# A change to a kernel

A Trainium2 kernel in raw Bass. Each change is traced through the code before it is run; then its result is given, and at the end why.

## The inputs

From the reference program:

~~~python
kernel_name = 'mk_xattn_ffn_d2_seqx_r2_41bdc3'
~~~

The reference program's inputs, by name, type and shape:

~~~text
x: float32 [8, 512, 512]
ctx_1024: float32 [8, 512, 512]
L0_xattn_Wq: float32 [512, 512]
L0_xattn_bq: float32 [512]
L0_xattn_Wk: float32 [512, 512]
L0_xattn_bk: float32 [512]
L0_xattn_Wv: float32 [512, 512]
L0_xattn_bv: float32 [512]
L0_xattn_Wo: float32 [512, 512]
L0_xattn_bo: float32 [512]
L0_ffn_Wc: float32 [512, 32, 4]
L0_ffn_bc: float32 [32, 4]
L0_ffn_W1: float32 [32, 4, 512, 32]
L0_ffn_b1: float32 [32, 4, 32]
L0_ffn_W2: float32 [32, 4, 512, 32]
L0_ffn_b2: float32 [32, 4, 512]
L1_xattn_igate_kernel: float32 [1536, 8]
L1_xattn_igate_bias: float32 [8]
L1_xattn_fgate_kernel: float32 [1536, 8]
L1_xattn_fgate_bias: float32 [8]
L1_ffn_W1: float32 [2048, 512]
L1_ffn_b1: float32 [2048]
L1_ffn_W2: float32 [512, 2048]
L1_ffn_b2: float32 [512]
~~~

## The kernel

This version passes the check below. Parts that the changes do not touch are left out, as marked.

~~~python
import concourse.bass as bass
from concourse import mybir
from contextlib import ExitStack
F32 = mybir.dt.float32
# ... lines 5 to 10 stand in the diff
P = 128
B, S, D = 8, 512, 512
T = S // P
C = D // P
LN_EPS = 1e-5
H0, DH0 = 16, 32
EXP, SETS, F = 32, 4, 32
ES = EXP * SETS
TG = EXP
GB = S // TG
G = B * GB
H1, DH1 = 8, 64
HID = 2048
HC = HID // P
QB = 127.0
ROUND = 12582912.0
# ... lines 27 to 42 left out
class Banks:
    def __init__(self, ctx, sems, nc, name, n, jobs, before=0):
        self.n = n
        self.before = [len(range(k, before, n)) for k in range(n)]
# ... lines 47 to 49 left out
        self.free = [sems.make(f"{name}_free{k}") for k in range(n)]
    def bank(self, j):
        return self.t[j % self.n]
    def base(self, b, j):
        return 0 if b is None else b * self.per[j % self.n] + self.before[j % self.n]
    def wait_free(self, eng, b, j):
        eng.wait_ge(self.free[j % self.n], self.base(b, j) + (j // self.n + 1))
    def wait_full(self, eng, b, j):
        eng.wait_ge(self.full[j % self.n], self.base(b, j) + (j // self.n + 1))
    def wait_read(self, eng, b, j):
        eng.wait_ge(self.free[j % self.n], self.base(b, j) + (j // self.n + 2))
    def give_ahead(self, eng):
        for k in range(self.n):
            eng.sem_inc(self.free[k], 1)
class Chain:
    def __init__(self, eng, sem, b, per, before=0):
        self.eng, self.sem, self.b, self.per, self.before, self.n = eng, sem, b, per, before, 0
    def step(self, ins, apart=False):
        self.n += 1
        ins.then_inc(self.sem, 1)
        self.eng.wait_ge(self.sem, self.b * self.per + (self.before + self.n))
        if apart:
            self.n += 1
            self.eng.sem_inc(self.sem, 1)
    def close(self):
        assert self.n == self.per, (self.n, self.per)
def make_identity(nc, pool, sem, ident):
    nc.gpsimd.memset(ident[:, :], 0.0).then_inc(sem, 1)
    pool.wait_ge(sem, 1)
    nc.gpsimd.affine_select(out=ident[:, :], in_=ident[:, :], compare_op=ALU.not_equal, fill=1.0,
                            base=0, pattern=[[-1, P]], channel_multiplier=1).then_inc(sem, 1)
class Ring(Banks):
    def wait_free(self, eng, base, j):
        eng.wait_ge(self.free[j % self.n], base + (j // self.n + 1))
    def wait_full(self, eng, base, j):
        eng.wait_ge(self.full[j % self.n], base + (j // self.n + 1))
    def wait_read(self, eng, base, j):
        eng.wait_ge(self.free[j % self.n], base + (j // self.n + 2))
ROOT_STEPS = 12
def inverse_root(nc, step, dst, src, eps, value, square, parts=range(4)):
    if 0 in parts:
        step(nc.vector.tensor_scalar(value, src, eps, None, ALU.add))
        step(nc.vector.tensor_scalar(dst.bitcast(I32), value.bitcast(I32), 1, None, ALU.logical_shift_right))
        step(nc.vector.tensor_scalar(dst.bitcast(I32), dst.bitcast(I32), -1, 0x5F3759DF, ALU.mult, ALU.add))
    for _ in [k for k in parts if k > 0]:
        step(nc.vector.tensor_tensor(square, dst, dst, ALU.mult))
        step(nc.vector.scalar_tensor_tensor(square, square, -0.5, value, ALU.mult, ALU.mult))
        step(nc.vector.scalar_tensor_tensor(dst, square, 1.5, dst, ALU.add, ALU.mult))
class Norm:
    def __init__(self, ctx, sems, nc, name):
        self.nc = nc
        sb = lambda n, shape: ctx.enter_context(nc.sbuf_tensor(f"{name}_{n}", shape, F32))
# ... lines 102 to 106 left out
        chain.step(last, apart=True)
        for t in range(T):
            last = self.nc.vector.bn_aggr(self.mv[:, t, :], self.stats[:, t, :])
        chain.step(last, apart=True)
    def scale(self, chain, parts=range(4)):
        inverse_root(self.nc, chain.step, self.rstd[:, :], self.mv[:, :, 1], LN_EPS, self.value[:, :], self.square[:, :], parts)
    def tile_result(self, src, dst, t):
        return self.nc.vector.tensor_scalar(dst[:, t, :], src[:, t, :], self.mv[:, t, 0:1], self.rstd[:, t:t + 1],
                                            ALU.subtract, ALU.mult)
# ... lines 116 to 123 left out
def attention_phase(nc, sems, A, scratch, pool_stack_in):
    ctx = ExitStack()
    sb = lambda name, shape, dt=F32: ctx.enter_context(nc.sbuf_tensor("a_" + name, shape, dt))
# ... lines 127 to 174 left out
    with ctx:
# ... lines 176 to 184 left out
        xn, xn1 = sb("xn", [P, T, D]), sb("xn1", [P, T, D])
# ... lines 186 to 233 left out
        with nc.Block() as block:
            def probs_out(copy, eng, U):
                turn.wait_full(eng, 0, entries["P", U])
                copy(probT[:, U // HM % 2, U % HM, :, :],
                     turn.bank(entries["P", U])[:, :].rearrange("p (k q) -> p k q", k=T)).then_inc(turn.free[entries["P", U] % 2], 1)
# ... lines 239 to 293 left out
            def _(act):
# ... lines 295 to 305 left out
                def turned(kind, b, n):
# ... lines 307 to 323 left out
                    nc.scalar.copy(dst, src).then_inc(turn.free[j % 2], 1)
                def product_out(kind, b, n):
# ... lines 326 to 330 left out
                    if kind == "V":
                        nc.scalar.copy(v[:, b % 2, n, :], src).then_inc(work.free[j % 2], 1)
                    else:
                        if b or n:
                            wait_stack(act, kind, b * GROUPS + n - 1)
                        nc.scalar.activation(parts[kind][:, 0, :], src, ACT.Identity,
                                             bias={"K": bk, "Q": bq}[kind][:, n:n + 1]).then_inc(hi_ready, 1)
                def exponentials(U):
# ... lines 339 to 342 left out
                    nc.scalar.activation(prob[:, U % 4, :], score.bank(U)[:, :], ACT.Exp, bias=negmax[:, u:u + 1],
                                         accum_out=sums[:, head_of(U), tile_of(U):tile_of(U) + 1]).then_inc(score.free[U % 3], 1)
# ... lines 345 to 362 left out
                for g in range(STEPS):
# ... lines 364 to 366 left out
                    if 1 <= g <= ALL and g % 2 == 1:
                        probs_out(nc.scalar.copy, act, g - 1)
# ... lines 369 to 388 left out
            def _(dve):
                dve.wait_ge(tie_ready, 1)
                nc.vector.tensor_scalar(tie[:, :], tie_i[:, :], 1e-6 / (TG - 1), None, ALU.mult).then_inc(tie_ready, 1)
                dve.wait_ge(tie_ready, 2)
                chain = Chain(dve, dve_chain, 0, 0)
                def low(kind, b, n):
                    j = jobs[kind, b, n]
                    dve.wait_ge(hi_ready, b * (2 * GROUPS) + (2 * n + (kind == "Q") + 1))
                    nc.vector.scalar_tensor_tensor(parts[kind][:, 1, :], work.bank(j)[:, :], {"K": bk, "Q": bq}[kind][:, n:n + 1],
                                                   parts[kind][:, 0, :].bitcast(F32), ALU.add, ALU.subtract).then_inc(work.free[j % 2], 1)
# ... lines 399 to 410 left out
                def scale_mixed(M):
# ... lines 412 to 414 left out
                    nc.vector.tensor_tensor(attnT[:, b % 2, m, :], mix.bank(M)[:, :], rsumT[:, :], ALU.mult).then_inc(mix.free[0], 1)
                def add_residual(b, t):
# ... lines 417 to 420 left out
                    nc.vector.tensor_tensor(x1[:, t, :], work.bank(j)[:, :], x1[:, t, :], ALU.add).then_inc(work.free[j % 2], 1)
                    work.wait_read(dve, 0, j)
                    return norm1.tile_stats(x1, t)
                def choose(b):
# ... lines 425 to 428 left out
                    nc.vector.scalar_tensor_tensor(
                        logit[:, :, :], work.bank(j)[:, :].rearrange("p (g t) -> p g t", g=GB), bc[:, 0:1],
                        tie[:, :].unsqueeze(1).to_broadcast([P, GB, TG]), ALU.add, ALU.add).then_inc(work.free[j % 2], 1)
# ... lines 432 to 437 left out
                norm0.on_vector(dve, chain, xs, xn).then_inc(xn_ready, 1)
                dve.wait_ge(xn_ready, 1)
                dve.sem_inc(xs_read, 1)
                low("K", 0, 0)
                low("Q", 0, 0)
                maximum(0)
                for g in range(STEPS):
# ... lines 445 to 449 left out
                    if g > 0:
                        for job in product_ended[g - 2]:
                            if job[0] in ("K", "Q"):
                                low(*job)
# ... lines 454 to 466 left out
                    if b + 1 < B:
# ... lines 468 to 475 left out
                        if RESULT_AT <= u < RESULT_AT + T:
                            last = norm0.tile_result(xs, xn, u - RESULT_AT)
# ... lines 478 to 496 left out
            def _(pe):
# ... lines 498 to 535 left out
                def turn_tiles(kind, b, n):
# ... lines 537 to 548 left out
                    src_of = {"CT": lambda t: cs[:, t, cols], "XT": lambda t: xn[:, t, cols], "NT": lambda t: xn1[:, t, cols],
# ... lines 550 to 617 left out
def experts_phase(nc, sems, A, scratch):
    ctx = ExitStack()
    sb = lambda name, shape, dt=F32: ctx.enter_context(nc.sbuf_tensor("b_" + name, shape, dt))
# ... lines 621 to 623 left out
    XH = EXP // HALVES
    NE = 4
# ... lines 626 to 630 left out
    with ctx:
# ... lines 632 to 635 left out
        xn, perm = sb("xn", [P, T, D]), sb("perm", [P, T, ES])
# ... lines 637 to 662 left out
        with nc.Block() as block:
            @block.sync
            def _(sp):
# ... lines 666 to 668 left out
                def load_tokens(n, b):
                    for t in range(T):
                        sp.wait_ge(tile_read[t], n + 1)
                        sp.sem_inc(sp_parted, 1)
                        sp.dma_start(xn[:, t, :], tok(scratch["xn1"])[b * T + t]).then_inc(xn_in[t], 16)
# ... lines 674 to 698 left out
            def _(pool):
# ... lines 700 to 710 left out
                nc.gpsimd.affine_select(out=mask[:, :], in_=mask[:, :], compare_op=ALU.is_ge, fill=0.0, base=0,
                                        pattern=[[-TG, GT]], channel_multiplier=1).then_inc(mask_ready, 1)
                pool.wait_ge(mask_ready, 2)
                nc.gpsimd.affine_select(out=mask[:, :], in_=mask[:, :], compare_op=ALU.is_ge, fill=0.0, base=TG - 1,
                                        pattern=[[TG, GT]], channel_multiplier=-1).then_inc(mask_ready, 1)
                pool.wait_ge(mask_ready, 3)
                with pool.Fori(0, HALVES) as h:
                    with pool.Fori(0, B) as b:
                        for t in range(T):
                            pool.wait_ge(perm_in[t], (h * B + b) * 16 + 16)
                            nc.gpsimd.tensor_tensor(blocks[:, t], perm[:, t, bass.ds(h * EH, EH)].unsqueeze(2).to_broadcast([P, EH, GT]),
                                                    mask[:, :].unsqueeze(1).to_broadcast([P, EH, GT]), ALU.mult).then_inc(blocks_ready, 1)
# ... lines 723 to 729 left out
            def _(pe):
# ... lines 731 to 735 left out
                with pe.Fori(0, HALVES) as h:
                    with pe.Fori(0, B) as b:
                        for t in range(T):
                            pe.wait_ge(xn_in[t], (h * B + b) * 16 + 16)
                            pe.wait_ge(blocks_ready, (h * B + b) * T + (t + 1))
                            xc = xn[:, t, :].rearrange("p (q c) -> p c q", c=C)
# ... lines 742 to 781 left out
            def out_of_gather(eng, copy, h, b, t, half, sems=()):
# ... lines 783 to 786 left out
                copy(chosen[:, 2 * half:2 * half + 2, :, bass.ds((b * T + t) * GT, GT)],
                     work.bank(j)[:, :].rearrange("p (c e g) -> p c e g", c=2, e=EH)).then_inc(work.free[j % 4], 1)
            def out_of_second(eng, copy, h, e, s):
# ... lines 790 to 792 left out
                copy(res[:, e % 2, s, :], work.bank(s)[:, :]).then_inc(work.free[s], 1)
            @block.scalar
            def _(act):
                act.wait_ge(b1_ready, 1)
                nc.scalar.copy(b1c[:, :], aux.bank(0)[:, 0:EXP]).then_inc(b1_ready, 1)
                act.wait_ge(b1_ready, 2)
                w2_d = A["L0_ffn_W2"].rearrange("(h e) s (p c) f -> h e p s (c f)", h=HALVES, c=C)
                with act.Fori(0, HALVES) as h:
# ... lines 801 to 806 left out
                    with act.Fori(0, B) as b:
                        for t in range(T):
                            out_of_gather(act, nc.scalar.copy, h, b, t, 0)
                    for j in range(GROUPS + 1):
                        if j >= 1:
                            for e in range((j - 1) * NE, j * NE):
                                if e + 2 < XH:
                                    load_w2(e + 2)
                                for s in (0, 2):
                                    out_of_second(act, nc.scalar.copy, h, e, s)
                        if j < GROUPS:
                            aux.wait_full(act, h * AUX, j)
                            act.sem_inc(w1_read, 1)
                            for e in range(NE):
                                last = nc.scalar.activation(inner[:, j % 2, e, :], aux.bank(j)[:, e * G:(e + 1) * G], ACT.Relu,
                                                            bias=b1c[:, bass.ds(h * XH + (j * NE + e), 1)])
                            last.then_inc(aux.free[j % 2], 1)
            @block.vector
            def _(dve):
                with dve.Fori(0, HALVES) as h:
# ... lines 827 to 829 left out
                    def out_of_turn(e):
# ... lines 831 to 833 left out
                        nc.vector.tensor_copy(w2T[:, e % 2, :].rearrange("q (p c) -> q c p", c=C),
                                              wt.bank(e)[:, :].rearrange("q (c p) -> q c p", c=C)).then_inc(wt.free[e % 2], 1)
# ... lines 836 to 844 left out
def tail_phase(nc, sems, A, scratch, out):
    ctx = ExitStack()
    sb = lambda name, shape, dt=F32: ctx.enter_context(nc.sbuf_tensor("c_" + name, shape, dt))
# ... lines 848 to 852 left out
    DV = DH1 + 1
# ... lines 854 to 856 left out
    PACK = 8
    XQ_JOBS, HT_JOBS, UP_JOBS = T * C // PACK, HC // PACK, HID // 512
    PIECES, W_JOBS = 2 * HID * D // (P * HID), HID // P // PACK
    PW = PIECES // 2
    NX = 3
    PERIOD = (("XQ", 0, -1), ("SCO", 0, 0), ("UP", 0, -1), ("W", 0, 0), ("ST", 0, 0), ("SC", 0, 1),
              ("SCO", 1, 0), ("W", 1, 0), ("MIX", 0, 0), ("UP", 1, -1), ("W", 2, 0), ("ST", 1, 0), ("SC", 1, 1),
              ("SCO", 2, 0), ("W", 3, 0), ("MIX", 1, 0), ("HT", 0, -1), ("DN", 0, -1), ("ST", 2, 0), ("SC", 2, 1),
              ("SCO", 3, 0), ("W", 4, 0), ("MIX", 2, 0), ("SC", 3, 1), ("UP", 2, -1), ("W", 5, 0), ("ST", 3, 0),
              ("HT", 1, -1), ("DN", 1, -1), ("MIX", 3, 0), ("XT", 0, 1), ("W", 6, 0), ("UP", 3, -1), ("G", 0, 1), ("W", 7, 0),
              ("HT", 2, -1), ("DN", 2, -1), ("ROWS", 0, 1), ("HT", 3, -1), ("DN", 3, -1))
    BANKS_OF = {"SCO": ("work", 2), "ST": ("work", 1), "XT": ("work", C), "G": ("work", 1), "ROWS": ("work", 1),
                "MIX": ("mix", 2), "SC": ("mix", 1), "XQ": ("ff", XQ_JOBS), "UP": ("ff", UP_JOBS), "HT": ("ff", HT_JOBS),
                "DN": ("ff", 1), "W": ("ff", W_JOBS), "TOTAL": ("ff", 1)}
    def items(p):
        made = [(kind, p + off, n) for kind, n, off in PERIOD if 0 <= p + off < B and (kind != "W" or p == 0)]
        return made + ([("TOTAL", 0, 0)] if p < 0 else [])
    job, count = {}, {"work": 0, "mix": 0, "ff": 0}
    for p in range(-1, B + 1):
        for kind, m, n in items(p):
            ring, banks = BANKS_OF[kind]
            job[kind, m, n] = count[ring]
            count[ring] += banks
    with ctx:
        ident, identb = sb("ident", [P, P]), sb("identb", [P, P], BF16)
        b2e = sb("b2e", [P, D])
        gk, gkv = sb("gk", [P, 3 * C, GM]), sb("gkv", [P, C, GM])
        gb = sb("gb", [P, 1])
# ... lines 885 to 890 stand in the diff
        x = sb("x", [P, NX, T, D])
        permT = sb("permT", [P, S])
        res = sb("res", [P, 2, GT, D])
        v = sb("v", [P, T, PAIRS, 2 * DH1 + 2])
        xn = sb("xn", [P, T, D])
        xT, cT = sb("xT", [P, C, S]), sb("cT", [P, C, S])
        gate_rows = sb("gate_rows", [H1, 4, S])
        later_rows = sb("later_rows", [H1, 2, LATER, P])
        aL = sb("aL", [P, 2, T, H1])
        ew = sb("ew", [P, LATER, H1])
        floor = sb("floor", [P, T, H1])
        negm = sb("negm", [P, 4, S])
        decay = sb("decay", [P, 4, S])
        gbc = sb("gbc", [P, 2, LATER * P])
        xg = sb("xg", [P, 2, LATER * P])
        ks = sb("ks", [P, 2, LATER, 2 * DH1])
        state = sb("state", [P, 2, LATER, DV])
        hraw = sb("hraw", [P, T, PAIRS, 2 * DH1 + 2])
# ... lines 909 to 914 left out
        xscale, xr, xdeq = sb("xscale", [P, T]), sb("xr", [P, T]), sb("xdeq", [P, 2, T])
        xq, xqT = sb("xq", [P, T, D], BF16), sb("xqT", [P, C, S], BF16)
        hid = sb("hid", [P, 2, HID])
        hscale, hr, hdeq = sb("hscale", [P, T]), sb("hr", [P, T]), sb("hdeq", [P, T])
        hq, hqT = sb("hq", [P, HID], BF16), sb("hqT", [P, HC, P], BF16)
        work = Ring(ctx, sems, nc, "c_work", 3, 3)
        ff = Ring(ctx, sems, nc, "c_ff", 3, 3)
        mix = Ring(ctx, sems, nc, "c_mix", 2, 2)
        const_in, const, filled, gk_zeroed = sem("const_in"), sem("const"), sem("filled"), sem("gk_zeroed")
# ... lines 924 to 939 left out
        scaled, x3_added, nmr_ready = sem("scaled"), sem("x3_added"), [sem(f"nmr_ready{k}") for k in range(2)]
        xh_ready, xr_ready, xround_ready, xq_ready, bias_added = (
            sem(n) for n in ("xh_ready", "xr_ready", "xround_ready", "xq_ready", "bias_added"))
        hid_ready, gelu_ready, hscale_ready, hround_ready, hq_ready = (
            sem(n) for n in ("hid_ready", "gelu_ready", "hscale_ready", "hround_ready", "hq_ready"))
        y_ready, y_stored = sem("y_ready"), sem("y_stored")
        w_in = [sem(f"w_in{k}") for k in range(2)]
        w_summed, w_total, rscale_ready = sem("w_summed"), sem("w_total"), sem("rscale_ready")
        w_scaled, w_taken, w_copied = sem("w_scaled"), sem("w_taken"), sem("w_copied")
        dve_chain, act_chain, pool_chain = sem("dve_chain"), sem("act_chain"), sem("pool_chain")
        identb_ready, gkv_ready = sem("identb_ready"), sem("gkv_ready")
        pe_parted, pool_parted, sp_parted, dve_parted, act_parted = (
            sem(n) for n in ("pe_parted", "pool_parted", "sp_parted", "dve_parted", "act_parted"))
        N_CONST = 5
# ... lines 954 to 959 stand in the diff
            ring.wait_full(eng, 0, job[kind, m, n] + k)
        def wait_read(eng, kind, m, n, k=0):
            ring = {"work": work, "mix": mix, "ff": ff}[BANKS_OF[kind][0]]
            ring.wait_read(eng, 0, job[kind, m, n] + k)
        with nc.Block() as block:
            @block.sync
            def _(sp):
                sp.wait_ge(gk_zeroed, 1)
                for k, name in enumerate(("igate", "fgate")):
                    sp.dma_start(gk[:, :, k * FG:k * FG + H1], A[f"L1_xattn_{name}_kernel"].rearrange("(c p) h -> p c h", p=P)
                                 ).then_inc(const_in, 16)
                    sp.dma_start(gb[k * FG:k * FG + H1, :], A[f"L1_xattn_{name}_bias"].rearrange("(h o) -> h o", o=1)
                                 ).then_inc(const_in, 16)
                sp.dma_start(b2e[:, :], A["L0_ffn_b2"].rearrange("e s d -> (e s) d")).then_inc(const_in, 16)
# ... lines 974 to 987 left out
                def load_v(m):
# ... lines 989 to 992 left out
                    for t in range(T):
                        sp.dma_start(v[:, t, :, 1:1 + 2 * DH1], ctx_pairs[m, t]).then_inc(v_in, 16)
# ... lines 995 to 1010 left out
                def load_g(m, p):
# ... lines 1012 to 1016 left out
                    for k in range(2):
                        sp.dma_start(gbc[half(k), p % 2, :], scratch["g"][m, 2 * p + k].partition_broadcast(DH1)).then_inc(g_in[p % 2], 16)
# ... lines 1019 to 1067 left out
                        store_y(f, 1)
                    if n < B:
                        load_v(n)
                    if f >= 0:
                        store_y(f, 2)
                    if n < B:
                        rows_out(n)
                    if f >= 0:
                        store_y(f, 3)
                    if n + 1 < B:
                        load_x(n + 1)
                sp.wait_ge(y_stored, B * T * 16)
            @block.gpsimd
            def _(pool):
                nc.gpsimd.memset(gk[:, :, :], 0.0).then_inc(gk_zeroed, 1)
# ... lines 1083 to 1089 stand in the diff
                    pool.wait_ge(seed_ready[k], m + 1)
                    for n in range(3):
                        chain.step(nc.gpsimd.tensor_tensor(sq, dst, dst, ALU.mult))
                        chain.step(nc.gpsimd.tensor_tensor(sq, sq, val, ALU.mult))
                        chain.step(nc.gpsimd.tensor_scalar(sq, sq, -0.5, 1.5, ALU.mult, ALU.add))
                        chain.step(nc.gpsimd.tensor_tensor(dst, dst, sq, ALU.mult))
                    pool.sem_inc(root_ready[k], 1)
                def norm_root(k, m):
                    newton(k, m, value[k][:, :], root[k][:, :], rstd[k][:, :])
                def pair_inputs(m, p):
                    for h in (2 * p, 2 * p + 1):
                        pool.wait_ge(m_in[h % 4], (m * (H1 // 4) + h // 4 + 1) * 16)
                        if h == 0:
                            pool.wait_ge(aL_ready, m + 1)
                        diag = negm[:, h % 4, :].rearrange("p (t i) -> p t i", t=T)
                        nc.gpsimd.tensor_tensor(diag, diag, aL[:, 0, :, h].unsqueeze(2).to_broadcast([P, T, P]), ALU.add).then_inc(shifted, 1)
                        pool.wait_ge(shifted, m * H1 + h + 1)
                        nc.gpsimd.affine_select(out=diag, in_=diag, compare_op=ALU.is_ge, fill=MASKED, base=0,
# ... lines 1108 to 1113 left out
                    nc.gpsimd.tensor_tensor(ks[:, p % 2, :, :].rearrange("p c (k d) -> p c k d", k=2),
                                            values_of(v)[:, 0:LATER, p, :].rearrange("p c (k d) -> p c k d", k=2),
                                            ew[:, :, 2 * p:2 * p + 2].unsqueeze(3).to_broadcast([P, LATER, 2, DH1]), ALU.mult).then_inc(ks_ready, 1)
# ... lines 1117 to 1122 left out
                    nc.gpsimd.tensor_tensor(xg[:, p % 2, :], xT[:, p, P:S], gbc[:, p % 2, :], ALU.mult).then_inc(xg_ready, 1)
# ... lines 1124 to 1134 left out
                norm_root(0, 0)
                pair_inputs(0, 0)
                pair_inputs(0, 1)
                for m in range(B):
                    pair_inputs(m, 2)
                    pair_inputs(m, 3)
                    if m + 1 < B:
                        norm_root(0, m + 1)
                    newton(2, m, f4[:, :], f5[:, :], f3[:, :])
                    add_heads(m)
                    norm_root(1, m)
                    add_bias(m)
                    if m + 1 < B:
                        pair_inputs(m + 1, 0)
# ... lines 1149 to 1155 stand in the diff
                def pair_decay(m, p):
                    for h in (2 * p, 2 * p + 1):
                        i = m * H1 + h
                        act.wait_ge(masked, i + 1)
                        if i >= 4:
                            wait_full(act, "MIX", (i - 4) // H1, (i - 4) % H1 // 2, h % 2)
                        nc.scalar.activation(decay[:, h % 4, :], negm[:, h % 4, :], ACT.Exp).then_inc(decay_ready, 1)
                def pair_out(m, p):
                    if p == 0 and m > 0:
                        act.wait_ge(x3_added, m * T)
                    for k in range(2):
                        j = job["MIX", m, p] + k
                        mix.wait_full(act, 0, j)
                        nc.scalar.copy(head_of(hraw, 2 * p + k), mix.bank(j)[:, 0:T * DV].rearrange("p (t d) -> p t d", t=T)
                                       ).then_inc(mix.free[j % 2], 1)
# ... lines 1171 to 1175 left out
                    for t in range(T):
                        if m * T + t >= 2:
                            act.wait_ge(square_read, m * T + t - 1)
                        nc.scalar.activation(square[:, t % 2, :].rearrange("p (a d) -> p a d", a=PAIRS), values_of(hraw)[:, t],
                                             ACT.Square).then_inc(square_ready, 1)
                def normalize(k, m):
                    act.wait_ge(nmr_ready[k], m + 1)
                    if k == 0 and m > 0:
                        act.wait_ge(xq_ready, m - 1)
                    if k == 1 and m + 1 < B:
                        wait_full(act, "XT", m + 1, 0, C - 1)
                    for t in range(T):
                        nc.scalar.activation(xn[:, t, :], x[:, m % NX, t, :], ACT.Identity, bias=nmr[k][:, t:t + 1],
                                             scale=rstd[k][:, t:t + 1]).then_inc((xn_ready, xh_ready)[k], 1)
# ... lines 1190 to 1196 stand in the diff
                        for k in range(2):
                            wait_full(act, "SCO", m - 1, PAIRS - 1, k)
                        act.sem_inc(act_parted, 1)
                        act.wait_ge(xg_ready, m * PAIRS)
                    for c in range(C):
                        j = job["XT", m, 0] + c
                        work.wait_full(act, 0, j)
                        nc.scalar.copy(xT[:, c, :], work.bank(j)[:, :]).then_inc(work.free[j % 3], 1)
                    for c in range(C):
                        work.wait_read(act, 0, job["XT", m, 0] + c)
                    act.sem_inc(xT_ready, C)
                def logs(m):
                    if m > 0:
                        wait_read(act, "ROWS", m - 1, 0)
# ... lines 1211 to 1213 left out
                    chain.step(nc.scalar.activation(row, work.bank(j)[FG:GM, :], ACT.Abs, bias=gb[FG:GM, :]))
                    chain.step(nc.scalar.activation(row, row, ACT.Exp, scale=-1.0))
                    nc.scalar.activation(row, row, ACT.Ln, bias=one[0:H1, :]).then_inc(log_ready, 1)
                def later_weights(m):
                    act.wait_ge(later_ready, m + 1)
                    nc.scalar.activation(later_rows[:, :, :, :], later_rows[:, :, :, :], ACT.Exp).then_inc(g_ready, 1)
                def floors(m):
                    act.wait_ge(aL_ready, m + 1)
                    if m > 0:
                        act.wait_ge(seed_ready[2], m)
                    nc.scalar.activation(floor[:, :, :], aL[:, 1], ACT.Exp, scale=-1.0).then_inc(floor_ready, 1)
                def copy_tokens(f):
                    if f > 0:
                        wait_full(act, "UP", f - 1, T - 1, UP_JOBS - 1)
# ... lines 1228 to 1241 stand in the diff
                        wait_full(act, "DN", (f * T + t - 1) // T, (t - 1) % T)
# ... lines 1243 to 1250 stand in the diff
                        act.wait_ge(w_taken, n - PIECES - 1)
                    elif n >= 2:
                        act.wait_ge(w_summed, n - 1)
                    if w == 0:
                        src = A["L1_ffn_W1"].rearrange("(k r p) d -> k p r d", p=P, k=PW)[r]
                        act.dma_start(hid[:, n % 2, :].rearrange("p (r d) -> p r d", d=D), src).then_inc(w_in[n % 2], 16)
                    else:
                        src = A["L1_ffn_W2"].rearrange("(k p) h -> k p h", p=P)[r]
                        act.dma_start(hid[:, n % 2, :], src).then_inc(w_in[n % 2], 16)
                def sum_weight(n):
                    act.wait_ge(w_in[n % 2], (n // 2 + 1) * 16)
                    nc.scalar.activation(hid[:, n % 2, :], hid[:, n % 2, :], ACT.Abs, accum_out=w_sums[:, n:n + 1]).then_inc(w_summed, 1)
                    load_weight(n + 2)
                def scale_weight(n):
                    act.wait_ge(rscale_ready, 1)
                    act.wait_ge(w_in[n % 2], ((n + PIECES) // 2 + 1) * 16)
                    nc.scalar.activation(hid[:, n % 2, :], hid[:, n % 2, :], ACT.Identity, bias=rnd[:, :],
                                         scale=rscale[:, n // PW:n // PW + 1]).then_inc(w_scaled, 1)
                def copy_weight(n):
                    r = n % PW
                    for k in range(W_JOBS):
                        j = job["W", 0, n] + k
                        ff.wait_full(act, 0, j)
                        src = ff.bank(j)[:, :].bitcast(BF16)
                        if n < PW:
                            rows = slice((4 * r + 2 * k) * P, (4 * r + 2 * k + 2) * P)
                            last = nc.scalar.copy(w1T[:, :, rows].rearrange("p c (r q) -> p c r q", q=P),
                                                  src.rearrange("p (r c q) -> p c r q", c=C, q=P))
                        else:
                            last = nc.scalar.copy(w2T[:, PACK * k:PACK * (k + 1), r * P:(r + 1) * P],
                                                  src.rearrange("p (k q) -> p k q", q=P))
                        last.then_inc(ff.free[j % 3], 1)
# ... lines 1283 to 1371 left out
            def _(dve):
# ... lines 1373 to 1376 left out
                def seed(k, m, src, eps, val, dst):
                    step(nc.vector.tensor_scalar(val, src, eps, None, ALU.add))
                    step(nc.vector.tensor_scalar(dst.bitcast(I32), val.bitcast(I32), 1, None, ALU.logical_shift_right))
                    nc.vector.tensor_scalar(dst.bitcast(I32), dst.bitcast(I32), -1, 0x5F3759DF, ALU.mult, ALU.add).then_inc(seed_ready[k], 1)
# ... lines 1381 to 1388 left out
                def shifts(k, m):
                    dve.wait_ge(root_ready[k], m + 1)
                    nc.vector.scalar_tensor_tensor(nmr[k][:, :], mv[k][:, :, 0], -1.0, rstd[k][:, :], ALU.mult, ALU.mult).then_inc(nmr_ready[k], 1)
                def add_scattered(m, t):
# ... lines 1393 to 1396 left out
                    nc.vector.tensor_tensor(x[:, m % NX, t, :], x[:, m % NX, t, :], mix.bank(j)[:, :], ALU.add).then_inc(mix.free[j % 2], 1)
                    mix.wait_read(dve, 0, j)
                    return tile_stats(0, m, t)
                def rows(m):
# ... lines 1401 to 1406 left out
                    step(nc.vector.tensor_tensor(row(1), row(1), row(0), ALU.subtract))
                    step(nc.vector.tensor_tensor_scan(row(2), one[0:H1, :].to_broadcast([H1, S]), row(1), 0.0, ALU.mult, ALU.add))
                    nc.vector.scalar_tensor_tensor(row(1), gates[0:H1, :], gb[0:H1, :], row(2),
                                                   ALU.add, ALU.subtract).then_inc(work.free[j % 3], 1)
# ... lines 1411 to 1417 left out
                    nc.vector.tensor_tensor(later_rows[:, 0], blocks(1, 0), ends, ALU.subtract)
                    step(nc.vector.tensor_tensor(later_rows[:, 1], ends, blocks(3, 1), ALU.subtract))
# ... lines 1420 to 1422 left out
                    nc.vector.tensor_scalar(row(3), row(3), -1.0, None, ALU.mult).then_inc(m_ready, 1)
                def columns(m):
# ... lines 1425 to 1432 left out
                    nc.vector.tensor_scalar(ew[:, :, :].rearrange("p c h -> p (c h)"), work.bank(j)[:, 2 * T * H1:(2 * T + LATER) * H1],
                                            1.0 / 8.0, None, ALU.mult).then_inc(work.free[j % 3], 1)
                    work.wait_read(dve, 0, j)
                    dve.sem_inc(aL_ready, 1)
                def products(m, p):
                    for k in range(2):
# ... lines 1439 to 1442 left out
                        nc.vector.scalar_tensor_tensor(decay[:, h % 4, :], work.bank(j)[:, :], DH1 ** -0.5, decay[:, h % 4, :],
                                                       ALU.mult, ALU.mult).then_inc(work.free[j % 3], 1)
                def states(m, p):
# ... lines 1446 to 1456 left out
                    for c in range(1, LATER):
                        last = nc.vector.scalar_tensor_tensor(st[:, c, :], st[:, c - 1, :], gbc[:, p % 2, c * P - 1:c * P],
                                                              bank[:, c * DV:(c + 1) * DV], ALU.mult, ALU.add)
                        if c < LATER - 1:
                            step(last)
                    last.then_inc(work.free[j % 3], 1)
                    work.wait_read(dve, 0, j)
                    dve.sem_inc(state_ready, 1)
                def norms(m):
                    total = hraw[:, :, :, 0:2 * DH1 + 2:2 * DH1 + 1]
                    pairs = f1[:, :].rearrange("p (t h k) -> p t h k", t=T, k=2)
                    dve.wait_ge(hraw_ready, m + 1)
                    for t in range(T):
                        last = nc.vector.scalar_tensor_tensor(pairs[:, t], total[:, t], -1.0, total[:, t], ALU.mult, ALU.max)
# ... lines 1471 to 1479 left out
                    step(nc.vector.scalar_tensor_tensor(f2[:, :], sumsq[:, :, :].rearrange("p t h -> p (t h)"), 1.0 / DH1, f1[:, :],
                                                        ALU.mult, ALU.mult))
                    step(nc.vector.tensor_tensor(f2[:, :], f2[:, :], f1[:, :], ALU.mult))
                    seed(2, m, f2[:, :], 1e-6, f4[:, :], f3[:, :])
                def scale_heads(m):
                    dve.wait_ge(root_ready[2], m + 1)
                    step(nc.vector.tensor_tensor(f1[:, :], f1[:, :], f3[:, :], ALU.mult))
                    pairs = f1[:, :].rearrange("p (t h k) -> p t h k", t=T, k=2)
                    for t in range(T):
                        val = values_of(hraw)[:, t].rearrange("p a (k d) -> p a k d", k=2)
                        nc.vector.tensor_tensor(val, val, pairs[:, t].unsqueeze(3).to_broadcast([P, PAIRS, 2, DH1]), ALU.mult).then_inc(scaled, 1)
                def stats_x3(m):
                    for t in range(T):
                        dve.wait_ge(x3_added, m * T + t + 1)
                        last = tile_stats(1, m, t)
                    moments(1, m, last)
                def token_scales(m):
                    dve.wait_ge(xh_ready, (m + 1) * T)
                    step(nc.vector.tensor_reduce(xscale[:, :], xn[:, :, :], AX.X, ALU.max, apply_absolute_value=True))
                    step(nc.vector.tensor_scalar(xscale[:, :], xscale[:, :], 1e-5, None, ALU.max))
                    step(nc.vector.reciprocal(xr[:, :], xscale[:, :]))
                    nc.vector.tensor_scalar(xr[:, :], xr[:, :], QB, None, ALU.mult).then_inc(xr_ready, 1)
                    dve.wait_ge(rscale_ready, 1)
                    nc.vector.tensor_scalar(xdeq[:, m % 2, :], xscale[:, :], wscale[:, 0:1], 1.0 / QB, ALU.mult, ALU.mult)
                def quantize_tokens(m):
# ... lines 1505 to 1511 stand in the diff
                    for k in range(UP_JOBS):
                        j = job["UP", f, t] + k
                        ff.wait_full(dve, 0, j)
                        nc.vector.scalar_tensor_tensor(hid[:, t % 2, k * 512:(k + 1) * 512], ff.bank(j)[:, :], xdeq[:, f % 2, t:t + 1],
                                                       b1[:, k * 512:(k + 1) * 512], ALU.mult, ALU.add).then_inc(ff.free[j % 3], 1)
                    for k in range(1, UP_JOBS):
                        wait_read(dve, "UP", f, t, k)
                    dve.sem_inc(hid_ready, 1)
                def scale_hidden(f, t):
                    dve.wait_ge(gelu_ready, f * T + t + 1)
                    s = slice(t, t + 1)
                    step(nc.vector.tensor_reduce(hscale[:, s], hid[:, t % 2, :], AX.X, ALU.max, apply_absolute_value=True))
                    step(nc.vector.tensor_scalar(hscale[:, s], hscale[:, s], 1e-5, None, ALU.max))
                    step(nc.vector.reciprocal(hr[:, s], hscale[:, s]))
                    nc.vector.tensor_scalar(hr[:, s], hr[:, s], QB, None, ALU.mult).then_inc(hscale_ready, 1)
                    nc.vector.tensor_scalar(hdeq[:, s], hscale[:, s], wscale[:, 1:2], 1.0 / QB, ALU.mult, ALU.mult)
                def quantize_hidden(f, t):
                    dve.wait_ge(hround_ready, f * T + t + 1)
                    if f * T + t > 0:
# ... lines 1531 to 1537 stand in the diff
                    if t == 0:
                        dve.wait_ge(bias_added, f + 1)
                    xt = x[:, f % NX, t, :]
                    nc.vector.scalar_tensor_tensor(xt, ff.bank(j)[:, :], hdeq[:, t:t + 1], xt, ALU.mult, ALU.add).then_inc(ff.free[j % 3], 1)
                    ff.wait_read(dve, 0, j)
                    dve.sem_inc(y_ready, 1)
                def weight_scales():
                    dve.wait_ge(w_summed, PIECES)
                    nc.vector.tensor_reduce(w_sum[:, :], w_sums[:, :].rearrange("p (w n) -> p w n", w=2), AX.X, ALU.add).then_inc(w_total, 1)
                    j = job["TOTAL", 0, 0]
                    ff.wait_full(dve, 0, j)
                    step(nc.vector.tensor_scalar(wscale[:, :], ff.bank(j)[:, 0:2], 1.0 / (HID * D), 1e-5, ALU.mult, ALU.max))
                    dve.sem_inc(ff.free[j % 3], 1)
                    nc.vector.reciprocal(rscale[:, :], wscale[:, :]).then_inc(rscale_ready, 1)
                def clip_weight(n):
                    dve.wait_ge(w_scaled, n + 1)
                    step(nc.vector.tensor_scalar(hid[:, n % 2, :], hid[:, n % 2, :], ROUND - 1.0, ROUND + 1.0, ALU.max, ALU.min))
                    if n >= 1:
                        wait_full(dve, "W", 0, n - 1, W_JOBS - 1)
                    nc.vector.tensor_scalar(hq[:, :], hid[:, n % 2, :], ROUND, None, ALU.subtract).then_inc(w_taken, 1)
# ... lines 1558 to 1639 left out
                        stats_x3(m)
                    if new:
                        columns(n)
                    if own:
                        shifts(1, m)
                    if old:
                        quantize_hidden(f, 3)
                    if own:
                        token_scales(m)
                        quantize_tokens(m)
                    if old:
                        finish(f, 3)
            @block.tensor
            def _(pe):
# ... lines 1654 to 1660 stand in the diff
                    for t in range(PACK if bf else T):
                        last = nc.tensor.transpose(to[:, t * P:(t + 1) * P], src_of(t), (identb if bf else ident)[:, :])
                    last.then_inc(banks.full[j % banks.n], 1)
                def scatter(m, t):
                    j = job["SC", m, t]
                    if t == 0:
                        pe.wait_ge(permT_in, m * 16 + 16)
                    pe.wait_ge(res_in[t % 2], ((m * T + t) // 2 + 1) * 16)
                    pe.sem_inc(pe_parted, 1)
                    mix.wait_free(pe, 0, j)
                    bank = mix.bank(j)
                    for g in range(GT):
                        nc.tensor.matmul(bank[g * TG:(g + 1) * TG, :], permT[:, t * P + g * TG:t * P + (g + 1) * TG], res[:, t % 2, g, :],
                                         start=True, stop=False, skip_group_check=True)
                    nc.tensor.matmul(bank[:, :], permT[:, t * P:(t + 1) * P], b2e[:, :], start=False, stop=True,
                                     skip_group_check=True).then_inc(mix.full[j % 2], 1)
                def turn_tokens(m):
                    pe.wait_ge(xn_ready, (m + 1) * T)
                    for c in range(C):
                        transposes(work, job["XT", m, 0] + c, lambda t: xn[:, t, c * P:(c + 1) * P])
# ... lines 1681 to 1728 left out
                        mix.wait_free(pe, 0, j + k)
                        pe.sem_inc(pe_parted, 1)
                        for i in range(T):
                            last = nc.tensor.matmul(mix.bank(j + k)[:, i * DV:(i + 1) * DV], decay[:, (2 * p + k) % 4, cols(i)],
                                                    head_of(v, 2 * p + k)[:, i], start=i == 0, stop=i == 0, skip_group_check=True)
                    pe.wait_ge(state_ready, m * PAIRS + p + 1)
                    pe.wait_ge(xg_ready, m * PAIRS + p + 1)
                    for i in range(1, T):
                        for k in range(2):
                            last = nc.tensor.matmul(mix.bank(j + k)[:, i * DV:(i + 1) * DV], xg[half(k), p % 2, cols(i - 1)],
                                                    state[half(k), p % 2, i - 1, :], start=False, stop=True, skip_group_check=True)
                            if i == T - 1:
                                last.then_inc(mix.full[(j + k) % 2], 1)
                def turn_quantized(f):
# ... lines 1743 to 1749 stand in the diff
                            wait_read(pe, "XQ", f, 0, k)
                        pe.sem_inc(pe_parted, 1)
                    for k in range(UP_JOBS):
                        j = job["UP", f, t] + k
                        ff.wait_free(pe, 0, j)
                        for c in range(C):
                            last = nc.tensor.matmul(ff.bank(j)[:, :], xqT[:, c, cols(t)], w1T[:, c, k * 512:(k + 1) * 512],
                                                    start=c == 0, stop=c == C - 1)
                        last.then_inc(ff.full[j % 3], 1)
# ... lines 1759 to 1765 stand in the diff
                    pe.sem_inc(pe_parted, 1)
                    j = job["DN", f, t]
                    ff.wait_free(pe, 0, j)
                    for k in range(HC):
                        last = nc.tensor.matmul(ff.bank(j)[:, :], hqT[:, k, :], w2T[:, k, :], start=k == 0, stop=k == HC - 1)
                    last.then_inc(ff.full[j % 3], 1)
                def turn_weight(n):
                    pe.wait_ge(w_taken, n + 1)
                    for k in range(W_JOBS):
                        transposes(ff, job["W", 0, n] + k, lambda i: hq[:, (PACK * k + i) * P:(PACK * k + i + 1) * P], bf=True)
                def total():
                    j = job["TOTAL", 0, 0]
                    ff.wait_free(pe, 0, j)
                    pe.wait_ge(w_total, 1)
                    nc.tensor.matmul(ff.bank(j)[:, 0:2], one[:, :].to_broadcast([P, P]), w_sum[:, :],
                                     start=True, stop=True).then_inc(ff.full[j % 3], 1)
                for p in range(-1, B + 1):
                    for kind, m, n in items(p):
# ... lines 1784 to 1801 left out
                        elif kind == "HT":
# ... lines 1803 to 1839 left out
~~~

## The check

Each version is built for the chip and then run in the instruction-level simulator with its race detector on. The run must end, and the outputs must be finite and agree with the reference within bounds. A version can fail by a data race, a semaphore race, a deadlock, NaN or inf, wrong values, a read of memory that it has not written, or a refusal by the build. The simulator fills memory that was never written with NaN and refuses most reads of bytes that still belong to an earlier tile. The race detector takes semaphore waits and drains, with what follows from them, as order. Queue order serves between TensorE's matmuls and transposes, except in the row-tile case below; on another engine it does not order a compute instruction's write after an earlier compute instruction's read, whatever the distance. It also counts as data races, when nothing orders them, two engines on one PSUM bank and 32-partition quadrant, reads included; two matmuls from different row tiles of one tiling mode into one bank and quadrant; and two Pool instructions in which different Q7 cores both read or both write the same 16 partitions, the cores being counted from each operand's start partition. A wait on an engine's compute instruction covers its earlier compute instructions. Most reads of SBUF or PSUM bytes last written under another tensor's name are refused, padding included.

## Change 1, to the kernel above

~~~diff
--- before.py
+++ after.py
@@ -5,6 +5,7 @@
 BF16 = mybir.dt.bfloat16
 F32R = mybir.dt.float32r
 I32 = mybir.dt.int32
+I16 = mybir.dt.int16
 ALU = mybir.AluOpType
 ACT = mybir.ActivationFunctionType
 AX = mybir.AxisListType
@@ -885,6 +886,7 @@
         b1, b2 = sb("b1", [P, HID]), sb("b2", [P, D])
         one = sb("one", [P, 1])
         rnd = sb("rnd", [P, 1])
+        rndo, unoff = sb("rndo", [P, 1]), sb("unoff", [P, 1])
         w1T, w2T = sb("w1T", [P, C, HID], BF16), sb("w2T", [P, HC, D], BF16)
         w_sums, w_sum = sb("w_sums", [P, PIECES]), sb("w_sum", [P, 2])
         wscale, rscale = sb("wscale", [P, 2]), sb("rscale", [P, 2])
@@ -954,6 +956,7 @@
         head_of = lambda tile, h: tile[:, :, h // 2, (h % 2) * DV:(h % 2 + 1) * DV]
         values_of = lambda tile: tile[:, :, :, 1:1 + 2 * DH1]
         cols = lambda t: slice(t * P, (t + 1) * P)
+        low = lambda a: a.bitcast(BF16)[:, 0:2 * P:2]
         half = lambda h: slice(DH1 * (h % 2), DH1 * (h % 2) + DH1)
         def wait_full(eng, kind, m, n, k=0):
             ring = {"work": work, "mix": mix, "ff": ff}[BANKS_OF[kind][0]]
@@ -1083,7 +1086,7 @@
                 for ring in (work, ff, mix):
                     ring.give_ahead(pool)
                 make_identity(nc, pool, const, ident)
-                for tile, fill in ((v[:, :, :, 0:1], 1.0), (v[:, :, :, 2 * DH1 + 1:2 * DH1 + 2], 1.0), (one[:, :], 1.0), (rnd[:, :], ROUND)):
+                for tile, fill in ((v[:, :, :, 0:1], 1.0), (v[:, :, :, 2 * DH1 + 1:2 * DH1 + 2], 1.0), (one[:, :], 1.0), (rnd[:, :], ROUND), (rndo[:, :], ROUND + 17152.0), (unoff[:, :], -17152.0)):
                     nc.gpsimd.memset(tile, fill).then_inc(filled, 1)
                 chain = Chain(pool, pool_chain, 0, 0)
                 def newton(k, m, val, sq, dst):
@@ -1149,7 +1152,7 @@
                         pair_inputs(m + 1, 1)
             @block.scalar
             def _(act):
-                act.wait_ge(filled, 4)
+                act.wait_ge(filled, 6)
                 act.wait_ge(const, 2)
                 nc.scalar.copy(identb[:, :], ident[:, :]).then_inc(identb_ready, 1)
                 chain = Chain(act, act_chain, 0, 0)
@@ -1190,7 +1193,7 @@
                 def round_tokens(m):
                     act.wait_ge(xr_ready, m + 1)
                     for t in range(T):
-                        nc.scalar.activation(xn[:, t, :], xn[:, t, :], ACT.Identity, bias=rnd[:, :],
+                        nc.scalar.activation(xn[:, t, :], xn[:, t, :], ACT.Identity, bias=rndo[:, :],
                                              scale=xr[:, t:t + 1]).then_inc(xround_ready, 1)
                 def front_copies(m):
                     if m > 0:
@@ -1228,14 +1231,14 @@
                     for k in range(XQ_JOBS):
                         j = job["XQ", f, 0] + k
                         ff.wait_full(act, 0, j)
-                        nc.scalar.copy(xqT[:, 2 * k:2 * k + 2, :].rearrange("p c s -> p (c s)"),
-                                       ff.bank(j)[:, :].bitcast(BF16)).then_inc(ff.free[j % 3], 1)
+                        nc.scalar.activation(xqT[:, 2 * k:2 * k + 2, :].rearrange("p c s -> p (c s)"),
+                                             ff.bank(j)[:, :].bitcast(I16), ACT.Identity, bias=unoff[:, :]).then_inc(ff.free[j % 3], 1)
                 def gelu(f, t):
                     act.wait_ge(hid_ready, f * T + t + 1)
                     nc.scalar.activation(hid[:, t % 2, :], hid[:, t % 2, :], ACT.Gelu).then_inc(gelu_ready, 1)
                 def round_hidden(f, t):
                     act.wait_ge(hscale_ready, f * T + t + 1)
-                    nc.scalar.activation(hid[:, t % 2, :], hid[:, t % 2, :], ACT.Identity, bias=rnd[:, :],
+                    nc.scalar.activation(hid[:, t % 2, :], hid[:, t % 2, :], ACT.Identity, bias=rndo[:, :],
                                          scale=hr[:, t:t + 1]).then_inc(hround_ready, 1)
                 def copy_hidden(f, t):
                     if f * T + t > 0:
@@ -1243,8 +1246,8 @@
                     for k in range(HT_JOBS):
                         j = job["HT", f, t] + k
                         ff.wait_full(act, 0, j)
-                        nc.scalar.copy(hqT[:, PACK * k:PACK * (k + 1), :].rearrange("p a b -> p (a b)"),
-                                       ff.bank(j)[:, :].bitcast(BF16)).then_inc(ff.free[j % 3], 1)
+                        nc.scalar.activation(hqT[:, PACK * k:PACK * (k + 1), :].rearrange("p a b -> p (a b)"),
+                                             ff.bank(j)[:, :].bitcast(I16), ACT.Identity, bias=unoff[:, :]).then_inc(ff.free[j % 3], 1)
                 def load_weight(n):
                     w, r = n % PIECES // PW, n % PW
                     if n >= PIECES + 2:
@@ -1505,7 +1508,7 @@
                     dve.wait_ge(xround_ready, (m + 1) * T)
                     if m > 0:
                         wait_full(dve, "XQ", m - 1, 0, XQ_JOBS - 1)
-                    nc.vector.tensor_scalar(xq[:, :, :], xn[:, :, :], ROUND, QB, ALU.subtract, ALU.min).then_inc(xq_ready, 1)
+                    dve.sem_inc(xq_ready, 1)
                 def expand(f, t):
                     if f * T + t == 0:
                         dve.wait_ge(ff_bias_in, 32)
@@ -1531,7 +1534,7 @@
                         wait_full(dve, "HT", (f * T + t - 1) // T, (t - 1) % T, HT_JOBS - 1)
                     else:
                         wait_full(dve, "W", 0, PIECES - 1, W_JOBS - 1)
-                    nc.vector.tensor_scalar(hq[:, :], hid[:, t % 2, :], ROUND, QB, ALU.subtract, ALU.min).then_inc(hq_ready, 1)
+                    dve.sem_inc(hq_ready, 1)
                 def finish(f, t):
                     j = job["DN", f, t]
                     ff.wait_full(dve, 0, j)
@@ -1654,7 +1657,7 @@
                 pe.wait_ge(const, 2)
                 pe.wait_ge(identb_ready, 1)
                 pe.wait_ge(gkv_ready, 1)
-                pe.wait_ge(filled, 4)
+                pe.wait_ge(filled, 6)
                 def transposes(banks, j, src_of, bf=False):
                     banks.wait_free(pe, 0, j)
                     to = banks.bank(j)[:, :].bitcast(BF16) if bf else banks.bank(j)[:, :]
@@ -1743,7 +1746,7 @@
                     pe.wait_ge(xq_ready, f + 1)
                     for k in range(XQ_JOBS):
                         transposes(ff, job["XQ", f, 0] + k,
-                                   lambda n: xq[:, n % T, (2 * k + n // T) * P:(2 * k + n // T + 1) * P], bf=True)
+                                   lambda n: low(xn[:, n % T, (2 * k + n // T) * P:(2 * k + n // T + 1) * P]), bf=True)
                 def up(f, t):
                     if t == 0:
                         for k in range(XQ_JOBS):
@@ -1759,7 +1762,7 @@
                 def turn_hidden(f, t):
                     pe.wait_ge(hq_ready, f * T + t + 1)
                     for k in range(HT_JOBS):
-                        transposes(ff, job["HT", f, t] + k, lambda c: hq[:, (PACK * k + c) * P:(PACK * k + c + 1) * P], bf=True)
+                        transposes(ff, job["HT", f, t] + k, lambda c: low(hid[:, t % 2, (PACK * k + c) * P:(PACK * k + c + 1) * P]), bf=True)
                 def down(f, t):
                     for k in range(HT_JOBS):
                         wait_read(pe, "HT", f, t, k)
~~~

### Trace

**1. The diff in order.**
- New dtype `I16`.
- New tiles `rndo`, `unoff`, each [P, 1] fp32, 8 bytes per partition together.
- New view `low`: fp32 read as BF16, every second element from 0.
- Two more Pool memsets on `filled`; ACT and PE now wait for 6.
- `round_tokens` and `round_hidden` use bias `rndo`.
- `copy_tokens` and `copy_hidden` read the ff bank as int16 and add `unoff`.
- `quantize_tokens` and `quantize_hidden` lose their VectorE instruction; `dve.sem_inc` raises `xq_ready` and `hq_ready`.
- `turn_quantized` and `turn_hidden` transpose from `xn` and `hid` rather than `xq` and `hq`.

**2. Arithmetic.** Does the low half hold the quantized integer?
- ROUND is 12582912, 0x4B400000. Adding 17152 (0x4300) gives 12600064, exact where the fp32 spacing is 1.
- With q in -127..127 the low half is 0x4300+q, 0x4281 to 0x437F.
- As bf16 these are positive, finite, normal numbers, so a transpose moves them unchanged. As int16 they are 17152+q.
- ACT then forms 17152+q-17152 = q, exact in bf16.
- 17152 is even, so ties round as before.
- The dropped `min QB` matters only above 127. Scaling by QB over the absolute maximum stays within a few ulps of 127 and rounds to 127.

The values agree.

**3. Operands.**
- `low` turns a [P, 128] fp32 slice into [P, 256] bf16 and takes 0:256:2, which is 128 low halves at even offsets. Starts are multiples of 2 bytes.
- The output slice `to[:, t*P:(t+1)*P]` has unit step and even length, so every pair is an aligned word. Eight slices of 256 bytes fill a 2 KiB bank.
- On PSUM, the Trainium skill lets ScalarE read any dtype at a multiple of its element size, so int16 is legal. The outputs lie in SBUF.

No operand is refused on what is printed.

**4. Constants.** The tuple now has six entries, each with `.then_inc(filled, 1)`. `act.wait_ge(filled, 6)` covers `rndo` and `unoff` before any use. `rnd` still serves `scale_weight`. An unseen wait for 4 elsewhere would still cover the first four memsets. Closed.

**5. Can `xn` be overwritten while PE transposes it?** `normalize(0, m)` waits `xq_ready, m - 1`, which formerly meant that VectorE had read `xn`; now it means only that rounding ended.
- Take m=2: XQ(0) is PE's first item in period 1, and SC(0..3, 2) come later in that period.
- `normalize` also waits `nmr_ready[0]` at 3. `shifts(0, 2)` raises it after `root_ready`, which Pool's Newton steps raise after `seed_ready`. The seed needs the statistics from `add_scattered(2, t)`, which reads the scatter banks.
- Those scatters are TensorE instructions behind XQ(0), and a wait on them covers it. For m=7 the same holds with XQ(5) and SC(·, 7) in period 6. For m=1 there is no XQ(-1).

`act.wait_ge(nmr_ready[k], m + 1)` closes it.

**6. Can `hid` be overwritten while PE transposes it?** `expand(f, t)` writes `hid[:, t % 2, :]`.
- PERIOD runs UP0, UP1, HT0, UP2, HT1, UP3, HT2, HT3. UP2 follows HT0, UP3 follows HT1, and the next token block's UP0 and UP1 follow HT2 and HT3.
- `ff.wait_full(dve, 0, j)` on UP therefore covers the transposes.

The read side is ordered: ACT rounds, `hround_ready` reaches VectorE, and its `sem_inc` releases PE.

**7. What else did the removed instructions order?** Their increments were engine increments, and a wait on one covers earlier VectorE work. The line just before `quantize_tokens` in `token_scales` is `nc.vector.tensor_scalar(xdeq[:, m % 2, :], ...)`, with no increment. Likewise `hdeq[:, s]` is written after the instruction carrying `hscale_ready`, with no increment.
- Before the change, `xq_ready` came from a VectorE instruction after the `xdeq` write. PE waited for it, UP followed, and `expand` waited for UP, so `xdeq` was covered.
- Now `dve.sem_inc(xq_ready, 1)` comes from the sequencer. On PSUM, the Trainium skill says that a sequencer increment can fire before dispatched engine work completes.
- The wait ahead of it, `xround_ready`, descends from `xr_ready`, raised on the instruction before the `xdeq` write.

**8. Does another wait cover `xdeq`?**
- For m≥1, `finish(f, 3)` follows `quantize_tokens(m)`; its `ff.wait_read(dve, 0, j)` waits for a later VectorE instruction and covers the write.
- For m=0, f is -1, so `old` is presumably false and no `finish` runs.
- In period 1 PE runs XQ(0), SCO(1, 0), UP(0, 0). The chain to UP(0, 0) is `xq_ready`, XQ full, ACT's copy, the XQ bank's `free`, then UP. None of these waits on VectorE work after the `xdeq` write.
- `products(1, 0)` may run between, but its printed increment is `work.free`, and PE's ST(1, 0) comes after UP(0, 0).
- `expand(0, 0)` then reads `xdeq[:, f % 2, t:t + 1]`, a scalar pointer, on the same engine. For VectorE, the Trainium skill says that the drain does not make a same-engine read after write safe.

VectorE's loop at lines 1558 to 1639 is left out. A `step` there between the two would cover the write; none of the printed dependencies demands one.

**9. And `hdeq`?** In period B, `own` is presumably false, so `quantize_hidden(f, 3)` is followed directly by `finish(f, 3)`, which reads `hdeq[:, 3:4]`.
- Its chain is `hscale_ready`, `hround_ready`, `dve.sem_inc(hq_ready, 1)`, HT, ACT's copy, DN. None covers the `hdeq` write.
- If `finish(f, 2)` stands between `scale_hidden(f, 3)` and there, its `wait_read` covers it; that order is not printed. For earlier t, the next `scale_hidden` may give covering steps.

This is possibly a second exposure of the same kind.

**10. Weighing.** Values, operands, constants and the moved `xn` and `hid` reads hold. Lost is the completion order that the removed VectorE instructions gave to the two dequantization scales. The earliest exposure is `xdeq[:, 0, :]`, written in `token_scales(0)` and read in `expand(0, 0)`; a possible one of `hdeq` in the last period comes later. The forecast is a data race on `xdeq`, with doubt left by the unprinted VectorE loop, where one intervening waited instruction would save it.

Verdict before the run: it fails with a data race (chance of passing: 35 in 100).

### Result

The version failed with a data race.

~~~text
RaceCondition: Single-core race (core 0)
READ(c_xdeq) without proper synchronization with prior op WRITE(c_xdeq) which is DVE instruction #1662, but this READ is only synchronized with DVE instructions through #1661.
Prior Instruction I-20741 : DVE TensorScalarPtr wait:S[c_rscale_ready]>=1 out=[dt.float32@c_xdeq_set:[[8, 128], [1, 4]]] in=[dt.float32@c_xscale_set:[[4, 128], [1, 4]], dt.float32@c_wscale_set:[[2, 128], [1, 1]], 0.007874015748031496] op0=AluOpType.mult reverse0=False op1=AluOpType.mult reverse1=False apply_transpose=False is_tensor_scalar_addr=False is_scalar_tensor_tensor=False is_tensor_tensor_scan=False negate_second_output=False 
Current Instruction I-20752 : DVE TensorScalarPtr wait:S[c_ff_full1]>=7 out=[dt.float32@c_hid_set:[[4096, 128], [1, 512]]] in=[dt.float32@c_ff1_set:[[512, 128], [1, 512]], dt.float32@c_xdeq_set:[[8, 128], [1, 1]], dt.float32@c_b1_set:[[2048, 128], [1, 512]]] op0=AluOpType.mult reverse0=False op1=AluOpType.add reverse1=False apply_transpose=False is_tensor_scalar_addr=False is_scalar_tensor_tensor=True is_tensor_tensor_scan=False negate_second_output=False  update:S[c_ff_free1]++1
~~~

## Trying a fix

Steps 7 and 8 found it: DVE #1662 is the `xdeq` write in `token_scales`; the later `expand` read is ordered only through #1661, likely the `xr` write before it. The `xdeq` write needs an awaited completion or an explicit drain; the patch gives step 9's `hdeq` write an awaited completion too.

~~~diff
--- before.py
+++ after.py
@@ -1504,5 +1504,5 @@
                     nc.vector.tensor_scalar(xr[:, :], xr[:, :], QB, None, ALU.mult).then_inc(xr_ready, 1)
                     dve.wait_ge(rscale_ready, 1)
-                    nc.vector.tensor_scalar(xdeq[:, m % 2, :], xscale[:, :], wscale[:, 0:1], 1.0 / QB, ALU.mult, ALU.mult)
+                    step(nc.vector.tensor_scalar(xdeq[:, m % 2, :], xscale[:, :], wscale[:, 0:1], 1.0 / QB, ALU.mult, ALU.mult))
                 def quantize_tokens(m):
                     dve.wait_ge(xround_ready, (m + 1) * T)
@@ -1528,5 +1528,5 @@
                     step(nc.vector.reciprocal(hr[:, s], hscale[:, s]))
                     nc.vector.tensor_scalar(hr[:, s], hr[:, s], QB, None, ALU.mult).then_inc(hscale_ready, 1)
-                    nc.vector.tensor_scalar(hdeq[:, s], hscale[:, s], wscale[:, 1:2], 1.0 / QB, ALU.mult, ALU.mult)
+                    step(nc.vector.tensor_scalar(hdeq[:, s], hscale[:, s], wscale[:, 1:2], 1.0 / QB, ALU.mult, ALU.mult))
                 def quantize_hidden(f, t):
                     dve.wait_ge(hround_ready, f * T + t + 1)
~~~

Each `step` puts an increment on the scale's write and makes VectorE wait for it, so the reads in `expand` and `finish` follow the completed writes. Both functions already use `step`, whose count grows with each call, and no other engine has to act for the wait to end. No tile is added. The remaining risk is a second lost order in the left-out VectorE lines, or a mismatch in the int16 path; both look small. Chance of passing: 86 in 100.

The patched version passed the check.

The run confirms that the reported `xdeq` race is gone and that no other fault stops the check; the patched version was not run on a chip. The patch cures the fault by completion order and keeps the whole change. VectorE gives up going on while either scale write is in flight. The `hdeq` hunk was not tested alone. That `step` counts and waits rests on its left-out definition.

## Why change 1 failed

The deciding rule is the one that steps 7 and 8 take from the PSUM and VectorE pages: completion is marked by an increment on the engine instruction or on a later compute instruction of its engine, not by a sequencer increment after it without a covering wait or drain before that increment, and VectorE's queue order alone does not make a read after write safe. Before the change, the awaited completions of the two quantizing instructions protected the scales. Harm on a chip is unclear: in measurement one intervening VectorE instruction removed the staleness, and whether one stands between this write and its read rests on the left-out loop.

The trace in hindsight. The forecast was right. Steps 7 and 8 decided it: the lost completion increment, then the search for another wait before `expand(0, 0)`. Step 8 left open whether the unprinted VectorE loop puts a waited instruction between write and read; the message settles that none does. Step 8 guessed `old` and step 9 guessed `own`, which that loop sets. The `hdeq` exposure that step 9 suspected was neither reported nor run alone; the patched version wraps that write too. It keeps the other changes, which bears out the closings on values, operands, `xn` and `hid` for the simulator.

To carry over. When an engine instruction that carries an increment is replaced by a bare `sem_inc`, list the earlier unsignalled reads and writes on that engine which its completion used to cover, and find another completion wait or drain before each later access that conflicts with one of them, including accesses on the same VectorE queue.
